# A change to a kernel

A Trainium2 kernel in raw Bass. Each change is traced through the code before it is run; then its result is given, and at the end why.

## The inputs

From the reference program:

~~~python
kernel_name = 'mk_hybrid_d1_jaxref_r8_c68f3c'
~~~

The reference program's inputs, by name, type and shape:

~~~text
L0_attn_a_x: float32 [4, 512, 128]
L0_attn_a_norm_w: float32 [2, 128]
L0_attn_a_in_proj_w: float32 [2, 512, 128]
L0_attn_a_conv_w: float32 [2, 256, 4]
L0_attn_a_conv_b: float32 [2, 256]
L0_attn_a_x_proj_w: float32 [2, 40, 256]
L0_attn_a_dt_w: float32 [2, 256, 8]
L0_attn_a_dt_b: float32 [2, 256]
L0_attn_a_A_log: float32 [2, 256, 16]
L0_attn_a_Dp: float32 [2, 256]
L0_attn_a_out_w: float32 [2, 128, 256]
L0_attn_b_Wq: float32 [128, 64]
L0_attn_b_Wk: float32 [128, 64]
L0_attn_b_Wg1: float32 [128, 16]
L0_attn_b_Wg2: float32 [16, 64]
L0_attn_b_Wv: float32 [128, 128]
L0_attn_b_Wg: float32 [128, 128]
L0_attn_b_bg: float32 [128]
L0_attn_b_Wo: float32 [128, 128]
L0_ffn_gate_w: float32 [8, 128]
L0_ffn_w1: float32 [8, 128, 512]
L0_ffn_b1: float32 [8, 512]
L0_ffn_w2: float32 [8, 512, 128]
L0_ffn_b2: float32 [8, 128]
~~~

## The kernel

This version passes the check below. Parts that the changes do not touch are left out, as marked.

~~~python
from contextlib import ExitStack
import numpy as np
import concourse.bass as bass
from concourse import mybir
P = 128
D = 128
B, SEQ = 4, 512
TOK = B * SEQ
NCH = 4
CH = TOK // NCH
LAYERS = 2
HALVES = 2
NST = 16
DTR = 8
# ... lines 15 to 17 left out
SPAN = 64
UNITS = TOK // SPAN
UPB = SEQ // SPAN
GRP = 4
# ... lines 22 to 47 left out
XW = 3 * 2 * NST + DTR
# ... lines 49 to 52 left out
def build(nc, io):
    with ExitStack() as ctx:
# ... lines 55 to 57 left out
        def sem(name):
            if name not in sems:
                sems[name] = ctx.enter_context(nc.semaphore(name))
            return sems[name]
        X = sb("X", [P, TOK])
        F = sb("F", [P, 8 * TOK])
        BIG = sb("BIG", [P, 12 * TOK])
        STK = sb("STK", [P, TOK], BF16)
        SEL = sb("SEL", [P, NST, P], BF16)
        AUX = sb("AUX", [P, TOK])
        WIN = sb("WIN", [P, LAYERS, 4 * P])
        XPW = sb("XPW", [P, LAYERS, HALVES, XW])
# ... lines 70 to 72 left out
        CST = sb("CST", [P, NCONST, P])
# ... lines 74 to 77 left out
        PS = ctx.enter_context(nc.psum_tensor("PS", [P, 8, CH], F32))
        ident = CST[:, C_ID, :]
# ... lines 80 to 86 left out
        def small(name, k=0):
            return SMT[:, SM[name] + k:SM[name] + k + 1]
        def ch(ap, c):
            return ap[:, c * CH:(c + 1) * CH]
        def flat(ap):
            return ap.rearrange("p a b -> p (a b)")
        xs = F[:, 0:2 * TOK].rearrange("p (m t) -> p m t", m=HALVES)
        zs = F[:, 2 * TOK:4 * TOK].rearrange("p (m t) -> p m t", m=HALVES)
        delta = F[:, 4 * TOK:6 * TOK].rearrange("p (m t) -> p m t", m=HALVES)
        u = F[:, 6 * TOK:8 * TOK].rearrange("p (m t) -> p m t", m=HALVES)
        Y = u
        def slot(par, k):
            return BIG[:, (9 * par + k) * 1024:(9 * par + k + 1) * 1024].rearrange("p (m t) -> p m t", m=HALVES)
# ... lines 100 to 105 stand in the diff
        state = BIG[:, 16384:18432].rearrange("p (m n t) -> p m n t", m=HALVES, n=NST)
        prod = [BIG[:, 18432 + k * 2048:20480 + k * 2048].rearrange("p (m n t) -> p m n t", m=HALVES, n=NST) for k in (0, 1)]
        rbm = [BIG[0:SPAN + NST, 22528 + k * 1024:23552 + k * 1024] for k in (0, 1)]
        ut = [AUX[0:SPAN + NST, k * 256:(k + 1) * 256] for k in (0, 1)]
        us = [AUX[:, 512 + k * 128:640 + k * 128].rearrange("p (m t) -> p m t", m=HALVES) for k in (0, 1)]
# ... lines 111 to 116 stand in the diff
        xdisp = F[:, 6144:6144 + SLOTS]
        hid = [F[:, 8704 + k * FJ * CAP:8704 + (k + 1) * FJ * CAP].rearrange("p (j s) -> p j s", j=FJ) for k in (0, 1)]
        xtok = F[:, 11264:11264 + TOK].rearrange("p (k d) -> p k d", d=P)
        fetched = F[:, 13312:13312 + TOK].rearrange("p (k d) -> p k d", d=P)
        diag = tile(3).rearrange("p (k d) -> p k d", d=P)
        B2R = STK[:, :].bitcast(F32).rearrange("p (e d) -> p e d", e=EXP)
# ... lines 123 to 159 left out
        def norm_act(act, k):
# ... lines 161 to 170 left out
            for c in range(NCH):
                act.wait_ge(sem("var_ps"), NCH * k + c + 1)
                nc.scalar.activation(ch(rs, c), PS[:, 4 + c, :], ACT.Ln, bias=eps_col).then_inc(sem("log_var"), 1)
            for c in range(NCH):
                act.wait_ge(sem("log_var"), NCH * k + c + 1)
                nc.scalar.activation(ch(rs, c), ch(rs, c), ACT.Exp, scale=-0.5).then_inc(sem("rstd"), 1)
        def norm_dve(dve, k):
            src, dst, xc, _, rs = norm_buffers(k)
            centre, w = NORMS[k]
            if centre:
                for c in range(NCH):
                    dve.wait_ge(sem("mean_ps"), NCH * centred_before(k) + c + 1)
                    nc.vector.tensor_tensor(ch(xc, c), ch(src, c), PS[:, c, :], ALU.subtract).then_inc(sem("centred"), 1)
            for c in range(NCH):
                dve.wait_ge(sem("rstd"), NCH * k + c + 1)
                if centre:
                    dve.wait_ge(sem("centred"), NCH * centred_before(k) + c + 1)
                    nc.vector.tensor_tensor(ch(dst, c), ch(xc, c), ch(rs, c), ALU.mult).then_inc(sem("norm_out"), 1)
                else:
                    nc.vector.scalar_tensor_tensor(out=ch(dst, c), in0=ch(src, c), scalar=small("norm_w", w),
                                                   in1=ch(rs, c), op0=ALU.mult, op1=ALU.mult).then_inc(sem("norm_out"), 1)
# ... lines 192 to 197 left out
        def _(sp):
            sp.dma_start(CST[:, :, :], io["consts"]).then_inc(sem("consts_loaded"), 16)
            sp.dma_start(X[:, :], io["x"]).then_inc(sem("x_loaded"), 16)
            sp.dma_start(SMT[:, :], io["small"]).then_inc(sem("small_loaded"), 16)
            sp.dma_start(WIN[:, :, :], io["w_in"]).then_inc(sem("mamba_loaded"), 16)
            sp.dma_start(XPW[:, :, :, :], io["w_x"]).then_inc(sem("mamba_loaded"), 16)
            sp.dma_start(DTW[96:96 + DTR + 1, :, :], io["w_dt"]).then_inc(sem("mamba_loaded"), 16)
            sp.dma_start(WOUT[:, :, :, :], io["w_out"]).then_inc(sem("mamba_loaded"), 16)
            sp.dma_start(F[0:96, 0:NST * P], io["sel"]).then_inc(sem("sel_loaded"), 16)
            sp.wait_ge(sem("zeros"), 1)
            for k in (0, 1):
                sp.dma_start(slots_in[k].rearrange("(p r) d -> p (r d)", p=P),
                             F[:, 6144:6144 + SLOTS]).then_inc(sem("slots_zeroed"), 16)
            for L in range(LAYERS):
# ... lines 212 to 218 stand in the diff
            sp.dma_start(W2[:, :, :, :], io["w2"]).then_inc(sem("experts_loaded"), 16)
            sp.dma_start(flat(B2R), io["b2"]).then_inc(sem("b2_loaded"), 16)
            for k in (0, 1):
                sp.wait_ge(sem("scattered"), 16 * NBLK * (k + 1))
                for e in range(EXP):
                    sp.dma_start(rows_in[:, NT * e:NT * e + 2, :],
                                 slots_in[k][e * CAP:e * CAP + 256, :].rearrange("(j p) d -> p j d", p=P)
                                 ).then_inc(sem(f"rows_loaded{e}"), 16)
                    sp.dma_start(rows_in[0:64, NT * e + 2, :],
                                 slots_in[k][e * CAP + 256:(e + 1) * CAP, :]).then_inc(sem(f"rows_loaded{e}"), 16)
                for e in range(EXP):
                    sp.wait_ge(sem("rows_made"), NT * (EXP * k + e + 1))
                    sp.dma_start(slots_out[k][e * CAP:e * CAP + 256, :].rearrange("(j p) d -> p j d", p=P),
# ... lines 232 to 234 left out
                if k == 0:
                    sp.dma_start(GW, io["w_gla"]).then_inc(sem("gla_loaded"), 16)
                    sp.dma_start(GC, io["gla_consts"]).then_inc(sem("gla_loaded"), 16)
            for c in range(NCH):
                sp.wait_ge(sem("moe_added"), NCH + c + 1)
                sp.dma_start(io["out"][:, c * CH:(c + 1) * CH], ch(X[:, :], c)).then_inc(sem("out_stored"), 16)
            sp.wait_ge(sem("slots_zeroed"), 32)
            sp.wait_ge(sem("rows_stored"), 16 * 2 * EXP * 2)
            sp.wait_ge(sem("out_stored"), 16 * NCH)
        @block.gpsimd
        def _(pool):
# ... lines 246 to 248 left out
            nc.gpsimd.tensor_copy(flat(SEL[0:96, :, :]), F[0:96, 0:NST * P]).then_inc(sem("sel_ready"), 1)
            for L in range(LAYERS):
                if L == 0:
                    pool.wait_ge(sem("norm_out"), norm_done(0))
                else:
                    pool.wait_ge(sem("state1"), L * UNITS)
                for par in (0, 1):
                    nc.gpsimd.memset(xpad(par)[:, :, 0:KCONV - 1], 0.0).then_inc(sem("pads_set"), 1)
                    pool.wait_ge(sem("pads_set"), 4 * L + 2 * par + 1)
                    nc.gpsimd.memset(rank(par)[96:P, :], 1.0).then_inc(sem("pads_set"), 1)
# ... lines 259 to 264 stand in the diff
                        pool.wait_ge(sem("ut_ps"), U0 + base + s - 1)
                    at = (base + s) * SPAN
                    sl = slice(at, at + SPAN) if isinstance(at, int) else bass.ds(at, SPAN)
                    nc.gpsimd.tensor_tensor(us[s % 2], delta[:, :, sl], xs[:, :, sl], ALU.mult).then_inc(sem("us_ready"), 1)
                def rows_of_b(s, base):
                    if not (isinstance(base, int) and base + s < 2):
                        pool.wait_ge(sem("v1_ps"), U0 + base + s - 1)
                        pool.wait_ge(sem("ut_ps"), U0 + base + s)
                    row = bt[:, base + s, :] if isinstance(base, int) else bt[:, bass.ds(base + s, 1), :].rearrange("p a n -> p (a n)")
                    nc.gpsimd.tensor_tensor(rbm[s % 2][0:SPAN, :].rearrange("p (n t) -> p n t", n=NST),
                                            CST[0:SPAN, C_MASK, 0:SPAN].unsqueeze(1).to_broadcast([SPAN, NST, SPAN]),
                                            row.unsqueeze(2).to_broadcast([SPAN, NST, SPAN]),
                                            ALU.mult).then_inc(sem("rb_ready"), 1)
# ... lines 278 to 300 stand in the diff
                    for s in range(2, UPB + 2):
                        pool_slot(s, UPB * b)
                for s in range(2, UPB):
                    pool_slot(s, UNITS - UPB, s + 2 < UPB)
                fold(UPB - 1, UNITS - UPB)
            for k in (0, 1):
                pool.wait_ge(sem("slots_zeroed"), 32)
                for t in range(NBLK):
# ... lines 309 to 311 left out
                    nc.gpsimd.indirect_dma_start(
                        out=slots_in[k], out_offset=bass.IndirectOffsetOnAxis(ap=IDX[:, 0, t:t + 1], axis=0),
# ... lines 314 to 322 left out
        def _(act):
            chain = [0]
            def link(ins):
                chain[0] += 1
                ins.then_inc(sem("act_chain"), 1)
                act.wait_ge(sem("act_chain"), chain[0])
# ... lines 329 to 331 left out
            nc.scalar.activation(flat(NEGA[:, :, :]), SMT[:, al:al + LAYERS * HALVES * NST], ACT.Exp).then_inc(sem("a_exp"), 1)
            norm_act(act, 0)
            for L in range(LAYERS):
                norm_act(act, 1 + L)
                act.wait_ge(sem("pads_set"), 4 * (L + 1))
                if L == 0:
# ... lines 338 to 351 stand in the diff
                            act.wait_ge(sem("inproj_ps"), 4 * q + m + 1)
# ... lines 353 to 379 stand in the diff
                        m, n = divmod(8 * part + j, NST)
                        sl = slice(tok0, tok0 + GRP * SPAN) if isinstance(tok0, int) else bass.ds(tok0, GRP * SPAN)
                        ins = nc.scalar.activation(
                            dec[gpar][:, m, :, n, 1:SPAN],
                            delta[:, m, sl].rearrange("p (j t) -> p j t", j=GRP)[:, :, 1:SPAN],
                            ACT.Exp, scale=NEGA[:, HALVES * L + m, n:n + 1])
                    if part == GRP - 1:
                        ins.then_inc(sem("decays_ready"), 1)
                def act_slot(s, base, group=True, turned=True):
                    if turned:
                        act.wait_ge(sem("ut_ps"), U0 + base + s + 3)
                        act.wait_ge(sem("v1_ps"), U0 + base + s + 1)
                        nc.scalar.activation(ut[s % 2], PS[0:SPAN + NST, 6, 0:256], ACT.Copy).then_inc(sem("ut_out"), 1)
                    if group:
                        g = s // GRP + 1
# ... lines 395 to 410 stand in the diff
                act_slot(0, 0)
                act_slot(1, 0)
                with act.Fori(0, B - 1) as b:
                    for s in range(2, UPB + 2):
# ... lines 415 to 422 stand in the diff
                nc.scalar.activation(RT[:, 1, :], RT[:, 0, :], ACT.Exp).then_inc(sem("route_exp"), 1)
                for c in range(NCH):
                    act.wait_ge(sem("rows_ps"), NCH * k + c + 1)
                    nc.scalar.activation(flat(xtok[:, 4 * c:4 * c + 4, :]), PS[:, 4 + c, :], ACT.Copy
                                         ).then_inc(sem("token_rows"), 1)
                for e in range(EXP):
                    for j in range(FJ):
# ... lines 430 to 432 left out
                        nc.scalar.activation(hid[e % 2][:, j, :], PS[:, 2 + j, 0:CAP], ACT.Relu,
                                             bias=small("b1", FJ * e + j)).then_inc(sem("hidden"), 1)
# ... lines 435 to 438 left out
            nc.scalar.activation(tile(5)[0:16, :], flat(PS[0:16, 0:4, :]), ACT.Copy).then_inc(sem("rank16"), 1)
# ... lines 440 to 444 left out
            nc.scalar.activation(tile(1)[0:kr, :], tile(0)[0:kr, :], ACT.Ln, bias=1.0).then_inc(sem("kg_log"), 1)
            act.wait_ge(sem("log_gate"), 1)
            nc.scalar.activation(tile(0)[0:kr, :], tile(2)[0:kr, :], ACT.Exp, scale=1.0 / 16).then_inc(sem("gla_decay"), 1)
            for c in range(NCH):
                act.wait_ge(sem("gate_ps"), c + 1)
                nc.scalar.activation(ch(xs[:, 0, :], c), PS[:, c, :], ACT.Silu, bias=small("bg")).then_inc(sem("gate_out"), 1)
            for i in range(2 * GT):
# ... lines 452 to 454 left out
                if i % GT == GT - 1:
                    th = i // GT
                    act.wait_ge(sem("o_ps"), th + 1)
                    nc.scalar.activation(tile(6)[:, th * QTOK:(th + 1) * QTOK], flat(PS[:, 6:8, :]), ACT.Copy
# ... lines 459 to 462 left out
        def _(dve):
            chain = [0]
            def link(ins):
                chain[0] += 1
                ins.then_inc(sem("dve_chain"), 1)
                dve.wait_ge(sem("dve_chain"), chain[0])
# ... lines 469 to 493 stand in the diff
                        if c >= 2:
                            dve.wait_ge(sem("xs_ready"), q - 1)
                        for j in range(KCONV):
                            for m in range(HALVES):
                                if j == 0:
                                    dve.wait_ge(sem("xb_out"), HALVES * q + m + 1)
                                tap = xpad(c % 2)[:, m, j:j + SEQ]
                                acc = slot(c % 2, 0)[:, m, :]
                                w = small("conv_w", KCONV * (HALVES * L + m) + j)
                                if j == 0:
                                    ins = nc.vector.tensor_scalar(acc, tap, w, small("conv_b", HALVES * L + m), ALU.mult, ALU.add)
                                else:
                                    ins = nc.vector.scalar_tensor_tensor(out=acc, in0=tap, scalar=w, in1=acc, op0=ALU.mult, op1=ALU.add)
                                if j < KCONV - 1:
                                    taps[0] += 1
                                    ins.then_inc(sem("taps"), 1)
                            if j < KCONV - 1:
                                dve.wait_ge(sem("taps"), taps[0])
# ... lines 512 to 529 stand in the diff
                        a0[:, m, :, 0:UNITS],
# ... lines 531 to 538 stand in the diff
                U0 = L * UNITS
                def dve_slot(s, base, groups):
                    par = s % 2
                    if s % GRP == 0 or (isinstance(base, int) and base + s == 0):
                        dve.wait_ge(sem("decays_ready"), (U0 + s) // GRP + 1 + groups)
                    if not (isinstance(base, int) and base + s == 0):
                        dve.wait_ge(sem("readout"), U0 + base + s)
                    for m in range(HALVES):
                        dve.wait_ge(sem(f"v{m}_ps"), U0 + base + s + 1)
                        nc.vector.tensor_tensor_scan(
                            state[:, m].rearrange("p n t -> p (n t)"),
                            dec[s // GRP % 2][:, m, s % GRP].rearrange("p n t -> p (n t)"),
                            flat(PS[:, 2 * m:2 * m + 2, :]), 0.0, ALU.mult, ALU.add).then_inc(sem(f"state{m}"), 1)
                    dve.wait_ge(sem("state0"), U0 + base + s + 1)
                    dve.wait_ge(sem("state1"), U0 + base + s + 1)
                    nxt = a0[:, :, :, base + s + 1] if isinstance(base, int) else a0[:, :, :, bass.ds(base + s + 1, 1)].rearrange("p m n i -> p m (n i)")
                    nc.vector.tensor_tensor(carry, nxt, state[:, :, :, SPAN - 1], ALU.mult).then_inc(sem("carried"), 1)
                    dve.wait_ge(sem("c_ps"), U0 + base + s + 1)
                    if not (isinstance(base, int) and base + s < 2):
                        dve.wait_ge(sem("y_ps"), U0 + base + s - 1)
# ... lines 559 to 564 stand in the diff
                    for s in range(2, UPB + 2):
# ... lines 566 to 580 stand in the diff
            dve.wait_ge(sem("x_again"), 16)
            dve.wait_ge(sem("outproj_added"), NCH * LAYERS)
            nc.vector.tensor_tensor(X[:, :], X[:, :], XN[:, :], ALU.add).then_inc(sem("stream_added"), 1)
            def by_block(ap):
                return ap.rearrange("p (b e) -> p b e", e=EXP)
            def over(ap):
                return ap.unsqueeze(2).to_broadcast([P, NBLK, EXP])
            def moe(k):
# ... lines 589 to 593 left out
                link(nc.vector.tensor_reduce(S[0], by_block(lg), AX.X, ALU.max))
                nc.vector.tensor_tensor(by_block(R[0]), by_block(lg), over(S[0]), ALU.subtract).then_inc(sem("shifted"), 1)
# ... lines 596 to 623 left out
                for t in range(NBLK):
                    nc.vector.tensor_scalar(diag[:, t, :], ident, S[7][:, t:t + 1], None, ALU.mult).then_inc(sem("diagonals"), 1)
# ... lines 626 to 631 left out
                for c in range(NCH):
                    dve.wait_ge(sem("moe_ps"), NCH * k + c + 1)
                    nc.vector.tensor_tensor(ch(X[:, :], c), ch(X[:, :], c), PS[:, 2 + c, :], ALU.add).then_inc(sem("moe_added"), 1)
            def made(k, e):
# ... lines 636 to 638 left out
                for i, (_, n) in enumerate(TILES):
                    nc.vector.tensor_tensor(rows_out[0:n, NT * e + i, :], PS[0:n, 6 + e % 2, i * P:(i + 1) * P],
                                            B2R[0:n, e, :], ALU.add).then_inc(sem("rows_made"), 1)
# ... lines 642 to 645 left out
            nc.vector.scalar_tensor_tensor(out=tile(2)[0:kr, :], in0=flat(PS[0:kr, 4:8, :]), scalar=0.0,
                                           in1=tile(1)[0:kr, :], op0=ALU.min, op1=ALU.subtract).then_inc(sem("log_gate"), 1)
            dve.wait_ge(sem("gla_decay"), 1)
            nc.vector.memset(tile(0)[0:kr, :].rearrange("p (s t) -> p s t", t=SEQ)[:, :, 0:1], 0.0).then_inc(sem("gla_decay0"), 1)
            for i in range(2 * GT):
# ... lines 651 to 656 left out
                nc.vector.scalar_tensor_tensor(out=kv, in0=flat(PS[:, 0:2, :]), scalar=DK ** -0.5, in1=vt,
                                               op0=ALU.mult, op1=ALU.mult).then_inc(sem("kv_done"), 1)
                dve.wait_ge(sem("decay_ps"), i + 1)
                dve.wait_ge(sem("kv_done"), i + 1)
                nc.vector.tensor_tensor_scan(st, flat(PS[:, 4:6, :]), kv, 0.0, ALU.mult, ALU.add).then_inc(sem("gla_state"), 1)
# ... lines 662 to 665 left out
                nc.vector.tensor_tensor(out, st, flat(PS[:, 0:2, :]), ALU.mult).then_inc(sem("qs_done"), 1)
# ... lines 667 to 669 left out
            for c in range(NCH):
                nc.vector.tensor_tensor(ch(xs[:, 1, :], c), ch(tile(6), c), ch(xs[:, 0, :], c), ALU.mult).then_inc(sem("o_gated"), 1)
            for c in range(NCH):
                dve.wait_ge(sem("attn_ps"), c + 1)
                nc.vector.tensor_tensor(ch(X[:, :], c), ch(X[:, :], c), PS[:, c, :], ALU.add).then_inc(sem("attn_added"), 1)
            moe(1)
        @block.tensor
        def _(pe):
            def mm(out, lhsT, rhs, start=True, stop=True):
                return nc.tensor.matmul(out, lhsT, rhs, start=start, stop=stop)
            pe.wait_ge(sem("consts_loaded"), 16)
            norm_pe(pe, 0)
            for L in range(LAYERS):
                norm_pe(pe, 1 + L)
# ... lines 684 to 706 stand in the diff
                        for m in range(2 * HALVES):
                            if c > 0:
                                if m < HALVES:
                                    pe.wait_ge(sem("xb_out"), HALVES * (q - 1) + m + 1)
                                else:
                                    pe.wait_ge(sem("z_out"), HALVES * (q - 1) + m - HALVES + 1)
# ... lines 713 to 728 stand in the diff
                    par = s % 2
                    pe.wait_ge(sem("us_ready"), U0 + base + s + 1)
                    if not (isinstance(base, int) and base + s == 0):
                        pe.wait_ge(sem("ut_out"), U0 + base + s)
                    if s % UPB == 0:
                        mm(PS[SPAN:SPAN + NST, 6, 0:256], zero_w, flat(CST[0:SPAN + NST, 0:2, :]))
                    else:
                        pe.wait_ge(sem("rb_ready"), U0 + base + s)
                        mm(PS[SPAN:SPAN + NST, 6, 0:256], rbm[1 - par].rearrange("p (n t) -> p n t", n=NST)[:, :, SPAN - 1],
                           ut[1 - par])
                    for m in range(HALVES):
# ... lines 740 to 750 stand in the diff
                    first = isinstance(base, int) and base + s == 0
                    pe.wait_ge(sem("ut_out"), U0 + base + s + 1)
                    pe.wait_ge(sem("rb_ready"), U0 + base + s + 1)
                    for m in range(HALVES):
                        if not first:
                            pe.wait_ge(sem(f"state{m}"), U0 + base + s)
                        for j in range(2):
                            nc.tensor.matmul(PS[:, 2 * m + j, :], ut[par][:, m * P:(m + 1) * P],
                                             rbm[par][:, j * CH:(j + 1) * CH], start=True, stop=False, skip_group_check=True)
                    pe.wait_ge(sem("carried"), U0 + L + base + s + 1)
                    for m in range(HALVES):
                        for j in range(2):
                            ins = nc.tensor.matmul(PS[:, 2 * m + j, :].rearrange("p (n t) -> p n t", t=SPAN)[:, :, 0], ident,
                                                   carry[:, m, 8 * j:8 * j + 8], start=False, stop=True, skip_group_check=True)
                        ins.then_inc(sem(f"v{m}_ps"), 1)
                    if not first:
                        pe.wait_ge(sem("readout"), U0 + base + s)
                    at = (base + s) * SPAN
                    sl = slice(at, at + SPAN) if isinstance(at, int) else bass.ds(at, SPAN)
# ... lines 770 to 772 left out
                    if not (isinstance(base, int) and base + s < 2):
# ... lines 774 to 779 left out
                pe_slot(1, 0)
                with pe.Fori(0, B - 1) as b:
                    for s in range(2, UPB + 2):
                        pe_slot(s, UPB * b)
                for s in range(2, UPB):
                    pe_slot(s, UNITS - UPB, s + 2 < UPB)
# ... lines 786 to 792 stand in the diff
            def moe(k):
                norm_pe(pe, 3 if k == 0 else 6)
                pe.wait_ge(sem("norm_out"), norm_done(3 if k == 0 else 6))
                for t in range(NBLK):
                    ins = mm(PS[:, 0, EXP * t:EXP * (t + 1)], XN[:, t * P:(t + 1) * P],
                             SMT[:, SM["gate"]:SM["gate"] + EXP])
                ins.then_inc(sem("logits_ps"), 1)
                for c in range(NCH):
                    for t in range(4):
                        ins = nc.tensor.transpose(PS[:, 4 + c, t * P:(t + 1) * P],
                                                  XN[:, (4 * c + t) * P:(4 * c + t + 1) * P], ident)
# ... lines 804 to 806 left out
                mm(PS[:, 2, 0:P], CST[:, C_ONE, :], RT[:, 3, :]).then_inc(sem("counts_ps"), 1)
# ... lines 808 to 846 left out
            for c in range(NCH):
                mm(PS[0:16, c, :], GW[:, GG1:GG1 + 16], ch(XN[:, :], c)).then_inc(sem("rank16_ps"), 1)
            pe.wait_ge(sem("rank16"), 1)
            for c in range(NCH):
                mm(PS[0:HEADS * DK, 4 + c, :], WG2[0:16, :], ch(tile(5)[0:16, :], c)).then_inc(sem("kg_ps"), 1)
            for c in range(NCH):
                mm(PS[:, c, :], GW[:, GG:GG + P], ch(XN[:, :], c)).then_inc(sem("gate_ps"), 1)
            pe.wait_ge(sem("gate_out"), NCH)
            pe.wait_ge(sem("gla_decay0"), 1)
            def part(i, bank, w0):
# ... lines 857 to 861 left out
            def read_out(i):
# ... lines 863 to 871 left out
                if g == GT - 1:
                    pe.wait_ge(sem("o_part"), i + 1)
                    nc.tensor.matmul(PS[:, 5, 0:2], ident, ident[:, 0:2], start=True, stop=True).then_inc(sem("o_ps"), 1)
            for i in range(2 * GT):
# ... lines 876 to 878 left out
                part(i, 2, GV).then_inc(sem("v_ps"), 1)
                if i >= 1:
                    pe.wait_ge(sem("qs_done"), i)
                part(i, 0, GK).then_inc(sem("k_ps"), 1)
# ... lines 883 to 887 left out
                part(i, 0, GQ).then_inc(sem("q_ps"), 1)
                read_out(i)
            norm_pe(pe, 5)
            for c in range(NCH):
                pe.wait_ge(sem("o_gated"), c + 1)
                mm(PS[:, c, :], GW[:, GO:GO + P], ch(xs[:, 1, :], c)).then_inc(sem("attn_ps"), 1)
# ... lines 894 to 922 left out
def kernel(**inputs):
# ... lines 924 to 927 left out
    at = {k[len("L0_attn_b_"):]: v for k, v in a.items() if k.startswith("L0_attn_b_")}
# ... lines 929 to 933 left out
    small = np.concatenate([
# ... lines 935 to 938 left out
    bc = xp[:, DTR:]
# ... lines 940 to 970 left out
~~~

## The check

Each version is built for the chip and then run in the instruction-level simulator with its race detector on. The run must end, and the outputs must be finite and agree with the reference within bounds. A version can fail by a data race, a semaphore race, a deadlock, NaN or inf, wrong values, a read of memory that it has not written, or a refusal by the build. The simulator fills memory that was never written with NaN and refuses most reads of bytes that still belong to an earlier tile.

## Change 1, to the kernel above

~~~diff
--- before.py
+++ after.py
@@ -100,6 +100,10 @@
         def xpad(par):
             return BIG[:, (9 * par + 7) * 1024:(9 * par + 7) * 1024 + HALVES * (SEQ + 3)].rearrange(
                 "p (m t) -> p m t", m=HALVES)
+        def split_rest(par):
+            return slot(par, 6)[0:96, 0, :]
+        def split_mid(par):
+            return slot(par, 5)[0:96, 0, :].bitcast(BF16)[:, 0:CH]
         def rank(par):
             return slot(par, 6)[:, 1, :]
         dec = [BIG[:, g * 8192:(g + 1) * 8192].rearrange("p (m j n t) -> p m j n t", m=HALVES, j=GRP, n=NST) for g in (0, 1)]
@@ -111,6 +115,8 @@
         bt = AUX[0:SPAN, 768:768 + UNITS * NST].rearrange("p (i n) -> p i n", n=NST)
         carry = AUX[:, 1280:1312].rearrange("p (m n) -> p m n", m=HALVES)
         zero_w = AUX[0:SPAN + NST, 1312:1328]
+        dp_diag = AUX[:, 1328:1328 + LAYERS * HALVES * P].rearrange("p (k d) -> p k d", d=P)
+        one_e = BIG[:, 18432:22528].rearrange("p (m t) -> p m t", m=HALVES)
         a0 = A0[:, :].rearrange("p (m n i) -> p m n i", m=HALVES, n=NST)
         rows_in = F[:, 0:EXP * NT * P].rearrange("p (k d) -> p k d", d=P)
         rows_out = F[:, 3072:3072 + EXP * NT * P].rearrange("p (k d) -> p k d", d=P)
@@ -212,7 +218,7 @@
                 sp.wait_ge(sem("inproj_ps"), 4 * NCH * (L + 1))
                 for k in (0, 1):
                     sp.dma_start(rbm[k][SPAN:SPAN + NST, :], io["momentum"]).then_inc(sem("momentum_rows"), 16)
-            sp.wait_ge(sem("y_out"), LAYERS * UNITS)
+            sp.wait_ge(sem("gated"), LAYERS * UNITS)
             sp.wait_ge(sem("state1"), LAYERS * UNITS)
             sp.dma_start(XN[:, :], io["x"]).then_inc(sem("x_again"), 16)
             sp.dma_start(W1[:, :, :], io["w1"]).then_inc(sem("experts_loaded"), 16)
@@ -259,6 +265,20 @@
                     pool.wait_ge(sem("pads_set"), 4 * L + 2 * par + 2)
                 if L == 0:
                     nc.gpsimd.memset(zero_w, 0.0).then_inc(sem("zero_set"), 1)
+                for c in range(NCH):
+                    q = NCH * L + c
+                    pool.wait_ge(sem("split_rest"), q + 1)
+                    rest, mid = split_rest(c % 2), split_mid(c % 2)
+                    part = slice(c * CH, (c + 1) * CH)
+                    nc.gpsimd.tensor_copy(mid, rest).then_inc(sem("split_mid"), 1)
+                    pool.wait_ge(sem("split_mid"), q + 1)
+                    nc.gpsimd.tensor_copy(STK[32:64, part], mid[32:64, :]).then_inc(sem("split_done"), 1)
+                    pool.wait_ge(sem("split_done"), 2 * q + 1)
+                    nc.gpsimd.tensor_tensor(STK[64:96, part], rest[64:96, :], mid[64:96, :], ALU.subtract).then_inc(sem("split_done"), 1)
+                for c in range(NCH):
+                    part = slice(c * CH, (c + 1) * CH)
+                    pool.wait_ge(sem("sp_low"), NCH * L + c + 1)
+                    nc.gpsimd.tensor_tensor(u[:, :, part], u[:, :, part], delta[:, :, part], ALU.subtract).then_inc(sem("sp_rest"), 1)
                 U0 = L * UNITS
                 def inputs_of(s, base):
                     if not (isinstance(base, int) and base + s < 2):
@@ -278,23 +298,20 @@
                 def fold(s, base):
                     p = prod[s % 2]
                     pool.wait_ge(sem("readout"), U0 + base + s + 1)
-                    for h in (8, 4):
-                        nc.gpsimd.tensor_tensor(p[:, :, 0:h, :], p[:, :, 0:h, :], p[:, :, h:2 * h, :], ALU.add
-                                                ).then_inc(sem("folded"), 1)
-                        if h == 8:
-                            pool.wait_ge(sem("folded"), 2 * (U0 + base + s) + 1)
+                    nc.gpsimd.tensor_tensor(p[:, :, 0:8, :], p[:, :, 0:8, :], p[:, :, 8:16, :], ALU.add).then_inc(sem("folded"), 1)
                 def pool_slot(s, base, more=True):
                     if more:
                         inputs_of(s + 2, base)
                         rows_of_b(s + 2, base)
                     if not (isinstance(base, int) and base + s == 0):
                         fold(s - 1, base)
-                pool.wait_ge(sem("delta_ready"), NCH * (L + 1))
                 pool.wait_ge(sem("bt_ready"), NCH * (L + 1))
                 pool.wait_ge(sem("inproj_ps"), 4 * NCH * (L + 1))
+                pool.wait_ge(sem("delta_ready"), NCH * L + 1)
                 for s in (0, 1):
                     inputs_of(s, 0)
                     rows_of_b(s, 0)
+                pool.wait_ge(sem("delta_ready"), NCH * (L + 1))
                 pool_slot(0, 0)
                 pool_slot(1, 0)
                 with pool.Fori(0, B - 1) as b:
@@ -338,14 +355,6 @@
                     act.wait_ge(sem("slots_zeroed"), 32)
                     act.wait_ge(sem("sel_ready"), 1)
                 for c in range(NCH + 1):
-                    if c > 0:
-                        q = NCH * L + c - 1
-                        par = (c - 1) % 2
-                        act.wait_ge(sem("xproj_ps"), q + 1)
-                        nc.scalar.activation(rank(par)[96:96 + DTR, :], PS[96:96 + DTR, 4, :], ACT.Copy).then_inc(sem("rank_ready"), 1)
-                        act.wait_ge(sem("bt_ps"), q + 1)
-                        nc.scalar.activation(flat(bt[:, UPB * (c - 1):UPB * c, :]), PS[0:SPAN, 5, 0:UPB * NST], ACT.Copy
-                                             ).then_inc(sem("bt_ready"), 1)
                     if c < NCH:
                         q = NCH * L + c
                         for m in range(HALVES):
@@ -353,27 +362,32 @@
                             if c >= 2:
                                 act.wait_ge(sem("conv_done"), q - 1)
                             nc.scalar.activation(xpad(c % 2)[:, m, KCONV - 1:], PS[:, m, :], ACT.Copy).then_inc(sem("xb_out"), 1)
-                    if c > 0:
-                        q = NCH * L + c - 1
-                        par = (c - 1) % 2
-                        act.wait_ge(sem("dt_ps"), q + 1)
-                        if c >= 3:
-                            act.wait_ge(sem("delta_ready"), q - 1)
-                        link(nc.scalar.activation(slot(par, 1), PS[:, 6:8, :], ACT.Abs))
-                        nc.scalar.activation(slot(par, 1), slot(par, 1), ACT.Exp, scale=-1.0).then_inc(sem("sp_e"), 1)
-                        act.wait_ge(sem("sp_u"), q + 1)
-                        link(nc.scalar.activation(slot(par, 3), slot(par, 2), ACT.Ln))
-                        nc.scalar.activation(slot(par, 4), slot(par, 3), ACT.Exp, scale=-1.0).then_inc(sem("sp_r"), 1)
-                    if c < NCH:
-                        q = NCH * L + c
                         for m in range(HALVES):
                             act.wait_ge(sem("inproj_ps"), 4 * q + HALVES + m + 1)
                             nc.scalar.activation(ch(zs[:, m, :], c), PS[:, HALVES + m, :], ACT.Silu).then_inc(sem("z_out"), 1)
-                        act.wait_ge(sem("conv_done"), q + 1)
+                    if c > 0:
+                        q = NCH * L + c - 1
+                        act.wait_ge(sem("xproj_ps"), q + 1)
+                        nc.scalar.activation(rank((c - 1) % 2)[96:96 + DTR, :], PS[96:96 + DTR, 4, :], ACT.Copy).then_inc(sem("rank_ready"), 1)
+                        act.wait_ge(sem("bt_ps"), q + 1)
+                        nc.scalar.activation(flat(bt[:, UPB * (c - 1):UPB * c, :]), PS[0:SPAN, 5, 0:UPB * NST], ACT.Copy
+                                             ).then_inc(sem("bt_ready"), 1)
+                        act.wait_ge(sem("dt_ps"), q + 1)
+                        nc.scalar.activation(delta[:, :, (c - 1) * CH:c * CH], PS[:, 6:8, :], ACT.Abs).then_inc(sem("sp_abs"), 1)
+                    if c < NCH:
+                        act.wait_ge(sem("conv_done"), NCH * L + c + 1)
                         nc.scalar.activation(xs[:, :, c * CH:(c + 1) * CH], slot(c % 2, 0), ACT.Silu).then_inc(sem("xs_ready"), 1)
-                act.wait_ge(sem("a0_arg"), L + 1)
-                nc.scalar.activation(a0[:, :, :, 0:UNITS], a0[:, :, :, 0:UNITS], ACT.Exp).then_inc(sem("a0_exp"), 1)
+                for c in range(NCH):
+                    part = slice(c * CH, (c + 1) * CH)
+                    act.wait_ge(sem("sp_abs"), NCH * L + c + 1)
+                    nc.scalar.activation(delta[:, :, part], delta[:, :, part], ACT.Exp, scale=-1.0).then_inc(sem("sp_e"), 1)
+                for c in range(NCH):
+                    part = slice(c * CH, (c + 1) * CH)
+                    act.wait_ge(sem("sp_u"), NCH * L + c + 1)
+                    act.wait_ge(sem("sp_low"), NCH * L + c + 1)
+                    nc.scalar.activation(one_e[:, :, part], one_e[:, :, part], ACT.Ln).then_inc(sem("sp_log"), 1)
                 act.wait_ge(sem("dec_zeroed"), L + 1)
+                act.wait_ge(sem("delta_ready"), NCH * L + 1)
                 U0 = L * UNITS
                 def decays(gpar, part, tok0):
                     for j in range(8):
@@ -395,16 +409,10 @@
                         if s % GRP == 0 and not (isinstance(base, int) and base + s < GRP):
                             act.wait_ge(sem("state1"), U0 + base + s)
                         decays(g % 2, s % GRP, base * SPAN + g * GRP * SPAN)
-                    if not (isinstance(base, int) and base + s < 2):
-                        sum_out(s - 2, base)
-                def sum_out(s, base):
-                    act.wait_ge(sem("y_ps"), U0 + base + s + 1)
-                    at = (base + s) * SPAN
-                    sl = slice(at, at + SPAN) if isinstance(at, int) else bass.ds(at, SPAN)
-                    nc.scalar.activation(Y[:, :, sl], PS[:, 7, 0:2 * SPAN].rearrange("p (m t) -> p m t", m=HALVES), ACT.Copy
-                                         ).then_inc(sem("y_out"), 1)
                 for part in range(GRP):
                     decays(0, part, 0)
+                act.wait_ge(sem("a0_arg"), L + 1)
+                nc.scalar.activation(a0[:, :, :, 0:UNITS], a0[:, :, :, 0:UNITS], ACT.Exp).then_inc(sem("a0_exp"), 1)
                 for i in (0, 1):
                     act.wait_ge(sem("ut_ps"), U0 + i + 1)
                     nc.scalar.activation(ut[i], PS[0:SPAN + NST, 6, 0:256], ACT.Copy).then_inc(sem("ut_out"), 1)
@@ -415,8 +423,6 @@
                         act_slot(s, UPB * b)
                 for s in range(2, UPB):
                     act_slot(s, UNITS - UPB, s < GRP, s + 2 < UPB)
-                sum_out(UPB - 2, UNITS - UPB)
-                sum_out(UPB - 1, UNITS - UPB)
             def moe(k):
                 norm_act(act, 3 if k == 0 else 6)
                 act.wait_ge(sem("shifted"), k + 1)
@@ -469,25 +475,13 @@
             taps = [0]
             dve.wait_ge(sem("a_exp"), 1)
             nc.vector.tensor_scalar(flat(NEGA[:, :, :]), flat(NEGA[:, :, :]), -1.0, None, ALU.mult).then_inc(sem("nega"), 1)
+            dve.wait_ge(sem("consts_loaded"), 16)
+            for k in range(LAYERS * HALVES):
+                nc.vector.tensor_scalar(dp_diag[:, k, :], ident, small("dp", k), None, ALU.mult).then_inc(sem("dp_ready"), 1)
             norm_dve(dve, 0)
             for L in range(LAYERS):
                 norm_dve(dve, 1 + L)
                 for c in range(NCH + 1):
-                    if c > 0:
-                        q = NCH * L + c - 1
-                        par = (c - 1) % 2
-                        dve.wait_ge(sem("xproj_ps"), q + 1)
-                        bc = PS[0:96, 4, :]
-                        rest = slot(par, 6)[0:96, 0, :]
-                        mid = slot(par, 5)[0:96, 0, :].bitcast(BF16)[:, 0:CH]
-                        part = slice((c - 1) * CH, c * CH)
-                        link(nc.vector.tensor_copy(STK[0:96, part], bc))
-                        nc.vector.tensor_tensor(rest, bc, STK[0:96, part], ALU.subtract).then_inc(sem("split_read"), 1)
-                        dve.wait_ge(sem("split_read"), q + 1)
-                        link(nc.vector.tensor_copy(mid, rest))
-                        nc.vector.tensor_copy(STK[32:64, part], mid[32:64, :])
-                        nc.vector.tensor_tensor(STK[64:96, part], rest[64:96, :], mid[64:96, :], ALU.subtract).then_inc(sem("split_done"), 1)
-                        dve.wait_ge(sem("split_done"), q + 1)
                     if c < NCH:
                         q = NCH * L + c
                         dve.wait_ge(sem("pads_set"), 4 * (L + 1))
@@ -512,18 +506,34 @@
                         ins.then_inc(sem("conv_done"), 1)
                     if c > 0:
                         q = NCH * L + c - 1
-                        par = (c - 1) % 2
-                        e, one_e, ln_u, inv_u, low = (slot(par, k) for k in range(1, 6))
-                        dve.wait_ge(sem("sp_e"), q + 1)
-                        nc.vector.tensor_scalar(one_e, e, 1.0, None, ALU.add).then_inc(sem("sp_u"), 1)
-                        dve.wait_ge(sem("sp_u"), q + 1)
-                        link(nc.vector.scalar_tensor_tensor(out=low, in0=one_e, scalar=-1.0, in1=e,
-                                                            op0=ALU.add, op1=ALU.subtract))
-                        dve.wait_ge(sem("sp_r"), q + 1)
-                        link(nc.vector.tensor_tensor(low, low, inv_u, ALU.mult))
-                        link(nc.vector.tensor_tensor(low, ln_u, low, ALU.subtract))
-                        nc.vector.scalar_tensor_tensor(out=delta[:, :, (c - 1) * CH:c * CH], in0=PS[:, 6:8, :], scalar=0.0, in1=low,
-                                                       op0=ALU.max, op1=ALU.add).then_inc(sem("delta_ready"), 1)
+                        part = slice((c - 1) * CH, c * CH)
+                        dve.wait_ge(sem("xproj_ps"), q + 1)
+                        bc = PS[0:96, 4, :]
+                        if c >= 3:
+                            dve.wait_ge(sem("split_done"), 2 * (q - 1))
+                        link(nc.vector.tensor_copy(STK[0:96, part], bc))
+                        nc.vector.tensor_tensor(split_rest((c - 1) % 2), bc, STK[0:96, part], ALU.subtract).then_inc(sem("split_rest"), 1)
+                        dve.wait_ge(sem("dt_ps"), q + 1)
+                        nc.vector.tensor_scalar(u[:, :, part], PS[:, 6:8, :], 0.0, None, ALU.max).then_inc(sem("sp_max"), 1)
+                dve.wait_ge(sem("split_done"), 2 * NCH * (L + 1))
+                dve.wait_ge(sem("xs_ready"), NCH * (L + 1))
+                dve.wait_ge(sem("dt_ps"), NCH * (L + 1))
+                nc.vector.memset(BIG[:, 0:16384].rearrange("p (s t) -> p s t", t=SPAN)[:, :, 0:1], 0.0).then_inc(sem("dec_zeroed"), 1)
+                nc.vector.memset(carry, 0.0).then_inc(sem("carried"), 1)
+                for c in range(NCH):
+                    q = NCH * L + c
+                    part = slice(c * CH, (c + 1) * CH)
+                    dve.wait_ge(sem("sp_e"), q + 1)
+                    nc.vector.tensor_scalar(one_e[:, :, part], delta[:, :, part], 1.0, None, ALU.add).then_inc(sem("sp_u"), 1)
+                    dve.wait_ge(sem("sp_u"), q + 1)
+                    nc.vector.scalar_tensor_tensor(out=delta[:, :, part], in0=one_e[:, :, part], scalar=-1.0, in1=delta[:, :, part],
+                                                   op0=ALU.add, op1=ALU.subtract).then_inc(sem("sp_low"), 1)
+                for c in range(NCH):
+                    q = NCH * L + c
+                    part = slice(c * CH, (c + 1) * CH)
+                    dve.wait_ge(sem("sp_log"), q + 1)
+                    dve.wait_ge(sem("sp_rest"), q + 1)
+                    nc.vector.tensor_tensor(delta[:, :, part], one_e[:, :, part], u[:, :, part], ALU.add).then_inc(sem("delta_ready"), 1)
                 dve.wait_ge(sem("delta_ready"), NCH * (L + 1))
                 for m in range(HALVES):
                     ins = nc.vector.tensor_tensor(
@@ -531,8 +541,6 @@
                         delta[:, m, :].rearrange("p (i t) -> p i t", t=SPAN)[:, :, 0].unsqueeze(1).to_broadcast([P, NST, UNITS]),
                         NEGA[:, HALVES * L + m, :].unsqueeze(2).to_broadcast([P, NST, UNITS]), ALU.mult)
                 ins.then_inc(sem("a0_arg"), 1)
-                nc.vector.memset(BIG[:, 0:16384].rearrange("p (s t) -> p s t", t=SPAN)[:, :, 0:1], 0.0).then_inc(sem("dec_zeroed"), 1)
-                nc.vector.memset(carry, 0.0).then_inc(sem("carried"), 1)
                 dve.wait_ge(sem("a0_exp"), L + 1)
                 nc.vector.memset(a0[:, :, :, 0:UNITS + 1:UPB], 0.0).then_inc(sem("a0_ready"), 1)
                 dve.wait_ge(sem("a0_ready"), L + 1)
@@ -559,6 +567,14 @@
                     nc.vector.tensor_tensor(prod[par].rearrange("p m n t -> p m (n t)"), state.rearrange("p m n t -> p m (n t)"),
                                             flat(PS[:, 4:6, :]).unsqueeze(1).to_broadcast([P, HALVES, NST * SPAN]),
                                             ALU.mult).then_inc(sem("readout"), 1)
+                    if not (isinstance(base, int) and base + s < 2):
+                        gate(s - 2, base)
+                def gate(s, base):
+                    dve.wait_ge(sem("y_ps"), U0 + base + s + 1)
+                    at = (base + s) * SPAN
+                    sl = slice(at, at + SPAN) if isinstance(at, int) else bass.ds(at, SPAN)
+                    nc.vector.tensor_tensor(Y[:, :, sl], PS[:, 7, 0:2 * SPAN].rearrange("p (m t) -> p m t", m=HALVES), zs[:, :, sl],
+                                            ALU.mult).then_inc(sem("gated"), 1)
                 dve_slot(0, 0, 0)
                 dve_slot(1, 0, 0)
                 with dve.Fori(0, B - 1) as b:
@@ -566,15 +582,8 @@
                         dve_slot(s, UPB * b, UPB // GRP * b)
                 for s in range(2, UPB):
                     dve_slot(s, UNITS - UPB, (UNITS - UPB) // GRP)
-                for c in range(NCH):
-                    dve.wait_ge(sem("y_out"), U0 + UPB * (c + 1))
-                    part = slice(c * CH, (c + 1) * CH)
-                    for m in range(HALVES):
-                        yt = Y[:, m, part]
-                        ins = nc.vector.scalar_tensor_tensor(out=yt, in0=xs[:, m, part], scalar=small("dp", HALVES * L + m),
-                                                             in1=yt, op0=ALU.mult, op1=ALU.add)
-                    link(ins)
-                    nc.vector.tensor_tensor(Y[:, :, part], Y[:, :, part], zs[:, :, part], ALU.mult).then_inc(sem("gated"), 1)
+                gate(UPB - 2, UNITS - UPB)
+                gate(UPB - 1, UNITS - UPB)
                 for c in range(NCH):
                     dve.wait_ge(sem("outproj_ps"), NCH * L + c + 1)
                     nc.vector.tensor_tensor(ch(X[:, :], c), ch(X[:, :], c), PS[:, c, :], ALU.add).then_inc(sem("outproj_added"), 1)
@@ -684,23 +693,6 @@
                 if L == 0:
                     pe.wait_ge(sem("mamba_loaded"), 64)
                 for c in range(NCH + 1):
-                    if c > 0:
-                        q = NCH * L + c - 1
-                        part = slice((c - 1) * CH, c * CH)
-                        pe.wait_ge(sem("xs_ready"), q + 1)
-                        if q % NCH:
-                            pe.wait_ge(sem("rank_ready"), q)
-                            pe.wait_ge(sem("split_read"), q)
-                            pe.wait_ge(sem("bt_ready"), q)
-                        for m in range(HALVES):
-                            ins = mm(PS[0:XW, 4, :], XPW[:, L, m, :], xs[:, m, part], m == 0, m == HALVES - 1)
-                        ins.then_inc(sem("xproj_ps"), 1)
-                        for k in range(UPB):
-                            at = (c - 1) * CH + k * SPAN
-                            for m in range(HALVES):
-                                ins = mm(PS[0:SPAN, 5, k * NST:(k + 1) * NST], xs[:, m, at:at + SPAN], XPW[:, L, m, 0:NST],
-                                         m == 0, m == HALVES - 1)
-                        ins.then_inc(sem("bt_ps"), 1)
                     if c < NCH:
                         q = NCH * L + c
                         pe.wait_ge(sem("norm_out"), norm_done(1 + L, c))
@@ -713,16 +705,34 @@
                             mm(PS[:, m, :], WIN[:, L, m * P:(m + 1) * P], ch(XN, c)).then_inc(sem("inproj_ps"), 1)
                     if c > 0:
                         q = NCH * L + c - 1
+                        part = slice((c - 1) * CH, c * CH)
+                        pe.wait_ge(sem("xs_ready"), q + 1)
+                        if q % NCH:
+                            pe.wait_ge(sem("rank_ready"), q)
+                            pe.wait_ge(sem("split_rest"), q)
+                            pe.wait_ge(sem("bt_ready"), q)
+                        for m in range(HALVES):
+                            ins = mm(PS[0:XW, 4, :], XPW[:, L, m, :], xs[:, m, part], m == 0, m == HALVES - 1)
+                        ins.then_inc(sem("xproj_ps"), 1)
+                        for k in range(UPB):
+                            at = (c - 1) * CH + k * SPAN
+                            for m in range(HALVES):
+                                ins = mm(PS[0:SPAN, 5, k * NST:(k + 1) * NST], xs[:, m, at:at + SPAN], XPW[:, L, m, 0:NST],
+                                         m == 0, m == HALVES - 1)
+                        ins.then_inc(sem("bt_ps"), 1)
                         pe.wait_ge(sem("rank_ready"), q + 1)
                         if q % NCH:
-                            pe.wait_ge(sem("delta_ready"), q)
+                            pe.wait_ge(sem("sp_abs"), q)
+                            pe.wait_ge(sem("sp_max"), q)
                         for m in range(HALVES):
                             ins = mm(PS[:, 6 + m, :], DTW[96:96 + DTR + 1, L, m * P:(m + 1) * P], rank((c - 1) % 2)[96:96 + DTR + 1, :])
                         ins.then_inc(sem("dt_ps"), 1)
-                pe.wait_ge(sem("split_done"), NCH * (L + 1))
+                pe.wait_ge(sem("split_done"), 2 * NCH * (L + 1))
                 pe.wait_ge(sem("sel_ready"), 1)
                 pe.wait_ge(sem("zero_set"), 1)
-                pe.wait_ge(sem("delta_ready"), NCH * (L + 1))
+                pe.wait_ge(sem("sp_abs"), NCH * (L + 1))
+                pe.wait_ge(sem("sp_max"), NCH * (L + 1))
+                pe.wait_ge(sem("dp_ready"), LAYERS * HALVES)
                 pe.wait_ge(sem("momentum_rows"), 32 * (L + 1))
                 U0 = L * UNITS
                 def turn(s, base):
@@ -740,11 +750,17 @@
                         ins = nc.tensor.transpose(PS[0:SPAN, 6, m * P:(m + 1) * P], us[par][:, m, :], ident)
                     ins.then_inc(sem("ut_ps"), 1)
                 def sum_y(s, base):
-                    pe.wait_ge(sem("folded"), 2 * (U0 + base + s) + 2)
+                    pe.wait_ge(sem("folded"), U0 + base + s + 1)
                     if not (isinstance(base, int) and base + s == 0):
-                        pe.wait_ge(sem("y_out"), U0 + base + s)
-                    for n in range(4):
-                        ins = mm(PS[:, 7, 0:2 * SPAN], ident, prod[s % 2][:, :, n, :], n == 0, n == 3)
+                        pe.wait_ge(sem("gated"), U0 + base + s)
+                    for n in range(8):
+                        ins = mm(PS[:, 7, 0:2 * SPAN], ident, prod[s % 2][:, :, n, :], n == 0, n == 7)
+                        if n == 0:
+                            at = (base + s) * SPAN
+                            sl = slice(at, at + SPAN) if isinstance(at, int) else bass.ds(at, SPAN)
+                            for m in range(HALVES):
+                                nc.tensor.matmul(PS[:, 7, m * SPAN:(m + 1) * SPAN], dp_diag[:, HALVES * L + m, :], xs[:, m, sl],
+                                                 start=False, stop=False, skip_group_check=True)
                     ins.then_inc(sem("y_ps"), 1)
                 def pe_slot(s, base, turned=True):
                     par = s % 2
@@ -786,7 +802,7 @@
                 sum_y(UPB - 2, UNITS - UPB)
                 sum_y(UPB - 1, UNITS - UPB)
                 for c in range(NCH):
-                    pe.wait_ge(sem("gated"), NCH * L + c + 1)
+                    pe.wait_ge(sem("gated"), U0 + UPB * (c + 1))
                     for m in range(HALVES):
                         ins = mm(PS[:, c, :], WOUT[:, L, m, :], Y[:, m, c * CH:(c + 1) * CH], m == 0, m == HALVES - 1)
                     ins.then_inc(sem("outproj_ps"), 1)
~~~

### Trace

1. Hunks in order.
   - Helpers `split_rest`, `split_mid` name parts of slots 6 and 5. `dp_diag` is AUX columns 1328:1840. `one_e` is BIG 18432:22528.
   - SP waits on `gated` instead of `y_out`.
   - Pool takes over the mid/low split of STK and `u -= delta`. Its fold is cut to one add, and its `delta_ready` wait is split in two.
   - ACT: `sum_out` is removed, the softplus passes are regrouped (`sp_abs`, `sp_e`, `sp_log`), and the a0 exponential moves after the first decays.
   - DVE: builds `dp_diag`, writes `u` from PSUM banks 6 and 7 (`sp_max`), zeroes dec earlier, and `gate` replaces the tail loop.
   - PE: inproj is issued before xproj. `sum_y` uses 8 identity matmuls plus two D matmuls. Outproj waits on per-unit `gated` counts.

2. Space and overlap. AUX has 2048 columns; bt ends at 1280, carry at 1312, zero_w at 1328 and dp_diag at 1840, so it fits. BIG has 24576 columns. Slots for par 1 end at 18432 and rbm starts at 22528, so `one_e` meets prod but neither of these. In layer 1, DVE writes `one_e` after `gate` has waited for all `y_ps`, hence after every fold and every PE read of prod. In the same layer prod is written by DVE after DVE's own `delta_ready` reads. No clash appears.

3. Does anything overwrite dp_diag? It is written before `norm_dve(dve, 0)`, and the buffers of `norm_buffers` are left out. zero_w at 1312:1328 survives norm 2 in the passing code, so norm 2 leaves at least those columns alone. Norm 0 cannot be decided from the printed lines. The identity read is covered by `consts_loaded`. PE waits for `dp_ready` 4, and 2 x 2 increments exist.

4. Split on Pool. DVE increments `split_rest` after reading bank 4 and STK. Pool copies rest to mid, waits `split_mid` q+1, writes STK[32:64] (count 2q+1), waits, then writes STK[64:96] (2q+2). For chunk 2 (c=3, q=2) DVE waits `split_done` 2*(2-1)=2, which is chunk 0 finished in par 0. For chunk 3 it waits 4, chunk 1 finished. PE waits 8 per layer, 16 after layer 1. All Pool operands are SBUF. The counts agree.

5. Front loop order, tested for a cycle. At c=1 PE runs inproj(1), needing `xb_out` and `z_out` of chunk 0, which ACT issues at c=0. PE then runs xproj(0) after `xs_ready` 1. ACT at c=1 does xb, z, rank(0), bt(0), abs(0), then xs(1). DVE runs conv(1), then split(0), then max(0). At c=4 only the chunk 3 work remains. xproj(1) needs `split_rest` 1, issued by DVE at c=1, before conv(2). No cycle is formed.

6. Banks 6 and 7 after `dt_ps`. ACT has `act.wait_ge(sem("dt_ps"), q + 1)` and then Abs from `PS[:, 6:8, :]`. DVE has `dve.wait_ge(sem("dt_ps"), q + 1)` and then `tensor_scalar(u[:, :, part], PS[:, 6:8, :], 0.0, ...)`. Is there an edge between them? Removed with the old block is DVE's wait on `sp_e`, then `sp_u` and `sp_r`, which put its read after ACT's Abs. Now DVE waits only `xproj_ps`, `split_done` for c>=3, its own chain and `dt_ps`. ACT waits `xproj_ps`, `bt_ps` and `dt_ps`.
   For chunk 0 both become eligible at `dt_ps` = 1, on all 128 partitions and the same two banks. PE's `sp_abs` and `sp_max` waits order only its next write after both reads. ACT's later xs(1) waits `conv_done`, which DVE issued before the max. DVE's next `xs_ready` dependence comes after the max. So the two reads are unordered for chunk 0.
   Chunk 3 is the same: DVE waits `dt_ps` 4, then the max; `sp_e` is waited only after it. The Trainium skill's PSUM page counts ScalarE reading with VectorE reading in one bank and quadrant as a collision, reads against reads included, with wrong data returned.

7. Is the older sharing of bank 4 the same case? DVE reads partitions 0:96 and ACT reads 96:104, which are different quadrants; the PSUM page lets those run together. Banks 6 and 7 have no such separation.

8. Softplus arithmetic. e=exp(-|x|), one_e=1+e, low=(one_e-1)-e, u=max(x,0)-low, delta=ln(one_e)+u. Dropping the division changes only a rounding-sized term. ACT's Ln overwrites one_e after `sp_low`, DVE's last reader. Pool reads delta before `sp_rest`, and DVE overwrites delta after it. Values are sound.

9. Early dec memset. BIG 0:16384 contains rank (PE read ended by `dt_ps` 4), slot 0 and xpad(0) (`xs_ready` 4) and rest/mid (`split_done` 8); all are waited. The first decays touch tokens 0:256, inside chunk 0, covered by `delta_ready` 4L+1. Later groups follow `a0_arg`, which follows all four. Pool's first inputs use tokens 0:128, also chunk 0, and its remaining wait precedes `pool_slot(0, 0)`.

10. Slots. `folded` is one per unit and PE waits U0+base+s+1. In slot s DVE's prod write waits `y_ps` base+s-1, and gate(s-2) waits the same value. sum_y(s-2) waits `gated` s-2, given by gate(s-3) in slot s-1. The last gates are 30 and 31, total 32 per layer. zs is covered by DVE's `xs_ready` wait, since ACT issues `z_out` of a chunk before its xs. The n=0 matmul opens bank 7 on all 128 columns, and the two 64-column D matmuls add with start=False. Outproj c=3 waits 32, so DVE's last bank 7 read precedes norm work there.

11. Weighing. Semaphore counts, layouts and values hold in the printed lines. The one fault carried through is the unordered ACT and DVE access of banks 6 and 7 after `dt_ps`, present in every chunk from the first. Whether the detector reports read against read is not shown, and that is the main doubt; norm 0's use of AUX is a lesser one. The forecast is a PSUM bank conflict, met at chunk 0 of layer 0.

Verdict before the run: it fails with a data race (chance of passing: 45 in 100).

### Result

The version failed with a data race.

~~~text
PsumBankConflict: PSUM bank conflict (core 0): DVE READ(PS) and the earlier Activation READ(PS) both use PSUM bank 6, partitions 0-31, and nothing orders them: the earlier instruction is Activation instruction #37 and engine DVE is only synchronized with Activation instructions through #35.
Prior Instruction I-1182 : ACT Activation wait:S[dt_ps]>=1 out=[dt.float32@F_set+8192:[[16384, 128], [2048, 2], [1, 512]]] in=[dt.float32@PS_set+3072:[[4096, 128], [1, 1024]], 0, 1, 0] func=ActivationFunctionType.Abs  update:S[sp_abs]++1
Current Instruction I-2195 : DVE TensorScalarPtr wait:S[dt_ps]>=1 out=[dt.float32@F_set+12288:[[16384, 128], [2048, 2], [1, 512]]] in=[dt.float32@PS_set+3072:[[4096, 128], [1, 1024]], 0] op0=AluOpType.max reverse0=False op1=AluOpType.bypass reverse1=False apply_transpose=False is_tensor_scalar_addr=False is_scalar_tensor_tensor=False is_tensor_tensor_scan=False negate_second_output=False  update:S[sp_max]++1
~~~

## Trying a fix

Step 6 found this: Activation #37 is the `Abs` of chunk 0, and DVE's `ALU.max` shares bank 6, both waiting only `dt_ps` >= 1. The repair is to order DVE's read after ACT's; waiting for `sp_abs` at `q + 1` does so for every chunk.

~~~diff
--- before.py
+++ after.py
@@ -515,4 +515,5 @@
                         nc.vector.tensor_tensor(split_rest((c - 1) % 2), bc, STK[0:96, part], ALU.subtract).then_inc(sem("split_rest"), 1)
                         dve.wait_ge(sem("dt_ps"), q + 1)
+                        dve.wait_ge(sem("sp_abs"), q + 1)
                         nc.vector.tensor_scalar(u[:, :, part], PS[:, 6:8, :], 0.0, None, ALU.max).then_inc(sem("sp_max"), 1)
                 dve.wait_ge(sem("split_done"), 2 * NCH * (L + 1))
~~~

`sp_abs` rises once per chunk, so `q + 1` names the right `Abs` in both layers. That `Abs` needs `dt_ps` and earlier `sp_max` counts, never the current max, and ACT issues it before waiting for the next `conv_done`-gated `xs`, so no cycle forms. Bank 7 is covered by the same edge. The remaining risk is a fault hidden behind this early stop, chiefly `dp_diag` in AUX against the left-out norm buffers. Chance of passing: 82 in 100.

The patched version failed with a data race.

~~~text
RaceCondition: Serialization hazard (Pool instruction with Q7 core 0 reading SBUF partitions 64-79 then Pool instruction with Q7 core 4 reading SBUF partitions 64-79): the earlier instruction is Pool instruction #16 and engine Pool is only synchronized with Pool instructions through #14 when the current instruction issues; two Q7 cores both reading, or both writing, the same 16 SBUF partitions at the same time can corrupt data and hang the Pool engine (seen on trn2 hardware). Make the Pool engine wait for the earlier instruction's completion before it issues the current one.
Earlier instruction:
I-191 :  PL TensorTensor wait:S[split_done]>=1 out=[dt.bfloat16@STK_set+131072:[[2048, 32], [1, 512]]] in=[dt.float32@BIG_set+1579008:[[24576, 32], [1, 512]], dt.bfloat16@BIG_set+3155968:[[49152, 32], [1, 512]]] op=AluOpType.subtract  update:S[split_done]++1
Current instruction:
[cut]
~~~

### A second try, on top of the first

The first fault is gone and another that it hid now shows. Pool #16 is the subtract writing `STK[64:96, part]`, chunk 0, waiting `split_done` >= 1. It starts at partition 64, so Q7 core 0 reads 64-79. The message is cut before the current instruction; in the code the next Pool instruction is chunk 1's `tensor_copy(mid, rest)`, starting at partition 0, so core 4 reads 64-79. Its only wait, DVE's `split_rest`, does not cover the subtract. After the last chunk, the 128-partition `u` subtract waits only for `sp_low` and meets the same cores. The change moved this split to Pool and left its last instruction without a wait. A wait for `2 * q + 2` right after each subtract covers both successors; the copy to `STK[32:64]` is already followed by such a wait.

~~~diff
--- before.py
+++ after.py
@@ -276,4 +276,5 @@
                     pool.wait_ge(sem("split_done"), 2 * q + 1)
                     nc.gpsimd.tensor_tensor(STK[64:96, part], rest[64:96, :], mid[64:96, :], ALU.subtract).then_inc(sem("split_done"), 1)
+                    pool.wait_ge(sem("split_done"), 2 * q + 2)
                 for c in range(NCH):
                     part = slice(c * CH, (c + 1) * CH)
~~~

Each chunk adds two increments, so `2 * q + 2` is exactly this subtract's count in both layers, and Pool waits only for its own issued work: no deadlock. The other printed Pool compute instructions after the split start at partition 0, so core and partition group agree. The waits of DVE and PE on `split_done` keep their totals. What remains is a further hidden fault, such as `dp_diag` sharing AUX with a left-out norm buffer. Chance of passing: 77 in 100.

The patched version passed the check.

The run confirms that both waits together pass; it was not run on a chip. They cure both faults and give up overlap of `Abs` with the max and of neighbouring chunks' Pool work. Corrections: "waits only for `sp_low` and meets the same cores" is false, since DVE waits `split_done` 8 per layer before `sp_low`; "start at partition 0" misses layer 1's `rank(par)[96:P, :]` memset, itself followed by a wait.

## Why change 1 failed

Two rules decide the runs. First, by the Trainium skill's PSUM page, two engines may not be in one bank and quadrant at once, read against read included. Before the change, DVE read `PS[:, 6:8, :]` after `sp_e`, `sp_u` and `sp_r`, each downstream of the Abs. PE's waits on `sp_abs` and `sp_max` protect only its next write.

Second, two Q7 cores must not both read, or both write, the same 16 partitions at once. Cores are counted from the operand's start partition, so a Pool instruction starting at 64 and the next starting at 0 and reaching past partition 64 put different cores on one group. The Trainium skill's GPSIMD page says that consecutive Pool instructions are no barrier between cores; a wait on the earlier one's semaphore is. Before the change these split steps ran on DVE, where no Q7 core took part.

A run on a chip would go wrong if the PSUM reads overlap: the PSUM page reports an error status and wrong data for colliding ScalarE and VectorE reads. The Q7 overlap can corrupt data and hang Pool.

The trace in hindsight. The forecast was right for the first fault, and step 6 decided it: same semaphore, same two banks, no edge. The result settles step 11's doubt whether read against read is reported.

Step 11's "The one fault carried through" missed a second. Step 4 checks Pool's counts and that its operands are in SBUF, but not which Q7 core reads which partitions from one chunk to the next.

Step 3's doubt about norm 0 rests on left-out lines; no fault there appeared in the patched version.

To carry over. When a rewrite moves a PSUM read ahead of waits it used to follow, list every other engine reading that bank and quadrant and find the edge between the two reads. When work moves to Pool, compare the start partitions of neighbouring instructions. Where they give one group of 16 partitions to two cores, make sure that a wait, direct or through another engine, puts the later instruction after the earlier one's completion.
